# A change to a kernel

A Trainium2 kernel in Tile for eight cores. Each change is traced through the code before it is run; then its result is given, and at the end why.

## The inputs

From the reference program:

~~~python
kernel_name = 'mk_cond_resid_d1_seqx_r2_f433bc'
~~~

The reference program's inputs, by name, type and shape, before any split over the cores:

~~~text
x: bfloat16 [16, 512, 512]
cond_1024: bfloat16 [16, 512]
L0_cond_position: bfloat16 [512, 8, 2]
L0_cond_mod_w: bfloat16 [512, 1536]
L0_cond_mod_b: bfloat16 [1536]
L0_cond_w_qkv: bfloat16 [512, 1536]
L0_cond_w_out: bfloat16 [512, 512]
L0_cond_q_norm_w: bfloat16 [32]
L0_cond_k_norm_w: bfloat16 [32]
~~~

## The kernel

This version passes the check below.

~~~python
import concourse.bass as bass
import concourse.tile as tile
from concourse import mybir
from concourse.masks import make_identity
BF, F16, F32 = mybir.dt.bfloat16, mybir.dt.float16, mybir.dt.float32
ALU = mybir.AluOpType
ACTF = mybir.ActivationFunctionType
AX = mybir.AxisListType
EPS = 1e-6
MS = 1.0
MESH = ("core_a", "core_b", "hbm")
def input_shard_spec():
    return {"x": (MESH, None, None), "cond_1024": (MESH, None)}
def kernel(tc, ins, outs):
    nc = tc.nc
    x, cond = ins["x"], ins["cond_1024"]
    pos, mod_w, mod_b = ins["L0_cond_position"], ins["L0_cond_mod_w"], ins["L0_cond_mod_b"]
    w_qkv, w_out = ins["L0_cond_w_qkv"], ins["L0_cond_w_out"]
    qnw, knw = ins["L0_cond_q_norm_w"], ins["L0_cond_k_norm_w"]
    out = outs[0]
    groups = [list(range(8))]
    import contextlib
    with contextlib.ExitStack() as es:
        const = es.enter_context(tc.sbuf_pool(name="const", bufs=1))
        work = es.enter_context(tc.sbuf_pool(name="work", bufs=2))
        rp = es.enter_context(tc.sbuf_pool(name="rp", bufs=3))
        big = es.enter_context(tc.sbuf_pool(name="big", bufs=2))
        ps_g = es.enter_context(tc.psum_pool(name="ps_g", bufs=2))
        ps_s = es.enter_context(tc.psum_pool(name="ps_s", bufs=2))
        ps_t = es.enter_context(tc.psum_pool(name="ps_t", bufs=2))
        nc.scalar.preload_act_table_set("natural_log_exp_and_others")
        c_sb = const.tile([2, 512], BF, name="c_sb")
        nc.sync.dma_start(out=c_sb[:], in_=cond[:, :])
        wrow = const.tile([1, 64], BF, name="wrow")
        nc.scalar.dma_start(out=wrow[:, 0:32], in_=qnw[:].unsqueeze(0))
        nc.scalar.dma_start(out=wrow[:, 32:64], in_=knw[:].unsqueeze(0))
        x_sb = [const.tile([128, 4, 512], BF, name=f"x_sb{b}") for b in range(2)]
        nc.sync.dma_start(out=x_sb[0][:], in_=x[0].rearrange("(t p) d -> p t d", p=128))
        pos_sb = const.tile([128, 4, 8, 2], BF, name="pos_sb")
        nc.scalar.dma_start(out=pos_sb[:], in_=pos.rearrange("(t p) j c -> p t j c", p=128))
        mb_sb = const.tile([1, 1536], BF, name="mb_sb")
        nc.scalar.dma_start(out=mb_sb[:], in_=mod_b[:].unsqueeze(0))
        wq_v = w_qkv.rearrange("(k p) c -> p k c", p=128)
        mw_v = mod_w.rearrange("(k p) c -> p k c", p=128)
        wq_sb = [const.tile([128, 4, 2, 256], BF, name=f"wq_sb{h}") for h in range(2)]
        mw_ss = const.tile([128, 4, 1024], BF, name="mw_ss")
        mw_g = const.tile([128, 4, 512], BF, name="mw_g")
        wv_sb = const.tile([128, 4, 512], BF, name="wv_sb")
        wo_sb = const.tile([128, 4, 512], BF, name="wo_sb")
        for qk in range(2):
            nc.scalar.dma_start(out=wq_sb[0][:, :, qk, :], in_=wq_v[:, :, qk * 512:qk * 512 + 256])
        nc.sync.dma_start(out=mw_ss[:], in_=mw_v[:, :, 0:1024])
        nc.sync.dma_start(out=wv_sb[:], in_=wq_v[:, :, 1024:1536])
        for qk in range(2):
            nc.scalar.dma_start(out=wq_sb[1][:, :, qk, :], in_=wq_v[:, :, qk * 512 + 256:qk * 512 + 512])
        nc.sync.dma_start(out=x_sb[1][:], in_=x[1].rearrange("(t p) d -> p t d", p=128))
        nc.sync.dma_start(out=mw_g[:], in_=mw_v[:, :, 1024:1536])
        nc.sync.dma_start(out=wo_sb[:], in_=w_out.rearrange("(k p) c -> p k c", p=128))
        ident = const.tile([128, 128], F16, name="ident")
        make_identity(nc, ident[:])
        ones2 = const.tile([1, 128], BF, name="ones2")
        nc.vector.memset(ones2[:], 1.0)
        onesf = const.tile([1, 2], F16, name="onesf")
        nc.vector.memset(onesf[:], 1.0)
        eps_t = const.tile([128, 1], F32, name="eps_t")
        nc.vector.memset(eps_t[:], EPS)
        qkr = [const.tile([128, 2, 2, 64, 8], F16, name=f"qkr{t}") for t in range(4)]
        for t in range(4):
            nc.gpsimd.memset(qkr[t][:, :, :, 32:64, :].rearrange("p h i e m -> p (h i) (e m)"), 0.0)
            nc.gpsimd.memset(qkr[t][:, :, :, 32, 4:8], MS)
        vaug = [const.tile([128, 4, 16, 33], F16, name=f"vaug{b}") for b in range(2)]
        for b in range(2):
            nc.gpsimd.memset(vaug[b][:, :, :, 32:33], 1.0)
        w_ps = ps_g.tile([128, 2, 32], F32, name="g")
        nc.tensor.matmul(w_ps[:], lhsT=ones2[:], rhs=wrow[:].rearrange("o (a e) -> o a e", a=2), start=True, stop=True)
        wt = const.tile([128, 2, 32], F32, name="wt")
        nc.vector.tensor_scalar_mul(wt[:, 0, :], w_ps[:, 0, :], 32 ** -0.5)
        nc.vector.tensor_copy(wt[:, 1, :], w_ps[:, 1, :])
        ss = const.tile([128, 8, 2], F32, name="ss")
        sT = const.tile([128, 4, 2], F16, name="sT")
        def mod_path():
            cT_ps = ps_g.tile([128, 4, 2], F32, name="g")
            for k in range(4):
                nc.tensor.matmul(cT_ps[:, k, :], lhsT=c_sb[:, k * 128:(k + 1) * 128], rhs=ident[0:2, 0:2], start=True, stop=True)
            cT = const.tile([128, 8], F32, name="cT")
            nc.vector.tensor_copy(cT[:], cT_ps[:].rearrange("p k b -> p (k b)"))
            e_c = const.tile([128, 8], F32, name="e_c")
            nc.scalar.activation(out=e_c[:], in_=cT[:], func=ACTF.Exp, scale=-1.0)
            nc.vector.tensor_scalar_add(e_c[:], e_c[:], 1.0)
            nc.vector.reciprocal(e_c[:], e_c[:])
            nc.vector.tensor_mul(sT[:].rearrange("p k b -> p (k b)"), e_c[:], cT[:])
            ss_ps = ps_g.tile([128, 8, 2], F32, name="g")
            for c in range(8):
                for k in range(4):
                    nc.tensor.matmul(ss_ps[:, c, :], lhsT=mw_ss[:, k, c * 128:(c + 1) * 128], rhs=sT[:, k, :], start=(k == 0), stop=False)
                nc.tensor.matmul(ss_ps[:, c, :], lhsT=mb_sb[:, c * 128:(c + 1) * 128], rhs=onesf[:], start=False, stop=True)
            nc.vector.tensor_copy(ss[:, 0:4, :], ss_ps[:, 0:4, :])
            nc.vector.tensor_scalar_add(ss[:, 4:8, :], ss_ps[:, 4:8, :], 1.0)
        CA = const.tile([128, 4, 32, 16], F16, name="CA")
        SB = const.tile([128, 4, 16, 16], F16, name="SB")
        cas = const.tile([128, 4, 2, 32], F32, name="cas")
        sbs = const.tile([128, 4, 2, 16], F32, name="sbs")
        wn = const.tile([128, 2, 8], F32, name="wn")
        nc.vector.tensor_scalar_mul(wn[:], wt[:, :, 1:16:2], -1.0)
        for qk in range(2):
            for r in range(2):
                cosb = pos_sb[:, :, :, 0]
                sinb = pos_sb[:, :, :, 1]
                wb = wt[:, qk, r:16:2].unsqueeze(1).to_broadcast([128, 4, 8])
                nc.vector.tensor_mul(cas[:, :, qk, r:16:2], cosb, wb)
                wb2 = (wn[:, qk, :] if r == 0 else wt[:, qk, 0:16:2]).unsqueeze(1).to_broadcast([128, 4, 8])
                nc.vector.tensor_mul(sbs[:, :, qk, r:16:2], sinb, wb2)
            nc.gpsimd.tensor_copy(cas[:, :, qk, 16:32], wt[:, qk, 16:32].unsqueeze(1).to_broadcast([128, 4, 16]))
        for t in range(4):
            for qk in range(2):
                nc.gpsimd.tensor_copy(CA[:, t].rearrange("p e (i m) -> p e i m", i=2)[:, :, :, qk * 4:qk * 4 + 4],
                                      cas[:, t, qk, :].unsqueeze(2).unsqueeze(3).to_broadcast([128, 32, 2, 4]))
                nc.gpsimd.tensor_copy(SB[:, t].rearrange("p e (i m) -> p e i m", i=2)[:, :, :, qk * 4:qk * 4 + 4],
                                      sbs[:, t, qk, :].unsqueeze(2).unsqueeze(3).to_broadcast([128, 16, 2, 4]))
        V, G = nc.vector, nc.gpsimd
        wc = [const.tile([128, 4, 32, 2, 8], F16, name=f"wc{h}") for h in range(2)]
        wm = [const.tile([128, 4, 16], F32, name=f"wm{h}") for h in range(2)]
        def center_mean(h):
            for k in range(4):
                V.tensor_reduce(out=wm[h][:, k, :], in_=wq_sb[h][:, k].rearrange("p a (n e) -> p (a n) e", e=32), op=ALU.add, axis=AX.X)
                if k % 2:
                    yield
            V.tensor_scalar_mul(wm[h][:], wm[h][:], 1.0 / 32)
        def center_sub(h, k, eng):
            eng.tensor_tensor(
                out=wc[h][:, k],
                in0=wq_sb[h][:, k].rearrange("p a c -> p (a c)").rearrange("p (m i e) -> p e i m", i=2, e=32),
                in1=wm[h][:, k, :].rearrange("p (m i) -> p i m", i=2).unsqueeze(1).to_broadcast([128, 32, 2, 8]),
                op=ALU.subtract)
        def center1():
            yield from center_mean(1)
            for k in range(4):
                center_sub(1, k, G)
            yield
        hT = [const.tile([128, 4, 512], F16, name=f"hT{b}") for b in range(2)]
        LNS = {}
        def ln_stats(b):
            mv = work.tile([128, 4, 2], F32, name="mv")
            for t in range(4):
                st = work.tile([128, 6], F32, name="bst")
                V.bn_stats(out=st[:], in_=x_sb[b][:, t, :])
                V.bn_aggr(out=mv[:, t, :], in_=st[:])
                if t % 2:
                    yield
            rs = work.tile([128, 4], F32, name="rs")
            nc.scalar.activation(out=rs[:], in_=mv[:, :, 1], func=ACTF.Ln, bias=eps_t[:])
            nc.scalar.activation(out=rs[:], in_=rs[:], func=ACTF.Exp, scale=-0.5)
            LNS[b] = (mv, rs)
        def ln_xn(b, eng):
            mv, rs = LNS[b]
            xn = work.tile([128, 4, 512], F16, name="xn", bufs=1)
            for t in range(4):
                eng.tensor_scalar(out=xn[:, t, :], in0=x_sb[b][:, t, :], scalar1=mv[:, t, 0:1], scalar2=rs[:, t:t + 1], op0=ALU.subtract, op1=ALU.mult)
            LNS[b] = xn
        def ln_hT(b, act_ks):
            xn = LNS[b]
            for k in range(4):
                tp = ps_g.tile([128, 512], F16, name="g")
                for t in range(4):
                    nc.tensor.transpose(tp[:, t * 128:(t + 1) * 128], xn[:, t, k * 128:(k + 1) * 128], ident[:])
                if k in act_ks:
                    nc.scalar.activation(out=hT[b][:, k, :], in_=tp[:], func=ACTF.Identity, scale=ss[:, 4 + k, b:b + 1], bias=ss[:, k, b:b + 1])
                else:
                    V.tensor_scalar(out=hT[b][:, k, :], in0=tp[:], scalar1=ss[:, 4 + k, b:b + 1], scalar2=ss[:, k, b:b + 1], op0=ALU.mult, op1=ALU.add)
                yield
        def ln1():
            yield from ln_stats(1)
            yield
            ln_xn(1, G)
            yield
        def qk_rope(b, t, h, eng):
            ps = ps_g.tile([128, 512], F32, name="g")
            for k in range(4):
                nc.tensor.matmul(ps[:], lhsT=hT[b][:, k, t * 128:(t + 1) * 128], rhs=wc[h][:, k].rearrange("p e a n -> p (e a n)"), start=(k == 0), stop=(k == 3))
            qf = rp.tile([128, 32, 16], F16, name="qf")
            nc.scalar.copy(out=qf[:].rearrange("p e n -> p (e n)"), in_=ps[:])
            sq = rp.tile([128, 32, 16], BF, name="sq")
            nc.scalar.activation(out=sq[:].rearrange("p e n -> p (e n)"), in_=ps[:], func=ACTF.Square)
            t1 = rp.tile([128, 32, 16], F16, name="t1")
            t2 = rp.tile([128, 8, 2, 16], F16, name="t2")
            sbv = SB[:, t].rearrange("p (j r) n -> p j r n", r=2)
            qv = qf[:, 0:16, :].rearrange("p (j r) n -> p j r n", r=2)
            def rot():
                eng.tensor_mul(t1[:], qf[:], CA[:, t])
                for r in range(2):
                    eng.tensor_mul(t2[:, :, r, :], qv[:, :, 1 - r, :], sbv[:, :, r, :])
                eng.tensor_add(t1[:, 0:16, :], t1[:, 0:16, :], t2[:].rearrange("p j r n -> p (j r) n"))
            if eng is G:
                rot()
            yield
            n = 16
            cur = sq
            while n >= 1:
                nxt = rp.tile([128, n, 16], BF if n > 4 else F32, name=f"sq{n}")
                V.tensor_add(nxt[:], cur[:, 0:n, :], cur[:, n:2 * n, :])
                cur = nxt
                n //= 2
            yield
            rstd = rp.tile([128, 16], F16, name="rstd")
            lnv = rp.tile([128, 16], F32, name="lnv")
            nc.scalar.activation(out=lnv[:], in_=cur[:, 0, :], func=ACTF.Ln, bias=eps_t[:], scale=1.0 / 32)
            nc.scalar.activation(out=rstd[:], in_=lnv[:], func=ACTF.Exp, scale=-0.5)
            if eng is V:
                rot()
            yield
            eng.tensor_mul(qkr[t][:, h, :, 0:32, :], t1[:].rearrange("p e (i m) -> p i e m", i=2),
                           rstd[:].rearrange("p (i m) -> p i m", i=2).unsqueeze(2).to_broadcast([128, 2, 32, 8]))
            yield
        QK = {}
        def qk_T(b, h):
            for pp in range(2):
                for qk in range(2):
                    tl = big.tile([128, 2, 512], F16, name=f"T{h}{qk}{pp}")
                    tp = ps_g.tile([128, 2, 512], F16, name="g")
                    for i in range(2):
                        m = qk * 4 + pp * 2 + i
                        for t in range(4):
                            nc.tensor.transpose(
                                tp[:, i, t * 128:(t + 1) * 128],
                                qkr[t][:, h].rearrange("p i e m -> p (i e) m")[:, :, m],
                                ident[:])
                    V.tensor_copy(tl[:], tp[:])
                    for i in range(2):
                        QK[b, qk, h * 4 + pp * 2 + i] = (tl, i)
                    yield
        def v_proj(b):
            for t in range(4):
                ps = ps_g.tile([128, 512], F32, name="g")
                for k in range(4):
                    nc.tensor.matmul(ps[:], lhsT=hT[b][:, k, t * 128:(t + 1) * 128], rhs=wv_sb[:, k, :], start=(k == 0), stop=(k == 3))
                nc.scalar.copy(out=vaug[b][:, t, :, 0:32], in_=ps[:].rearrange("p (h e) -> p h e", e=32))
                yield
        wob = [const.tile([128, 4, 512], F16, name=f"wob{b}") for b in range(2)]
        def gate(b):
            srep = work.tile([128, 4, 128], F16, name="srep", bufs=1)
            G.tensor_copy(srep[:], sT[:, :, b:b + 1].to_broadcast([128, 4, 128]))
            yield
            ps = ps_g.tile([128, 512], F32, name="g")
            for k in range(4):
                nc.tensor.matmul(ps[:], lhsT=srep[:, k, :], rhs=mw_g[:, k, :], start=(k == 0), stop=False)
            nc.tensor.matmul(ps[:], lhsT=ones2[:], rhs=mb_sb[:, 1024:1536], start=False, stop=True)
            g = work.tile([128, 512], F32, name="gate", bufs=1)
            nc.scalar.copy(out=g[:], in_=ps[:])
            for k in range(4):
                G.tensor_mul(wob[b][:, k, :], wo_sb[:, k, :], g[:])
            yield
        osb = [const.tile([128, 4, 512], F16, name=f"osb{b}") for b in range(2)]
        def score_max(b, pr, qts):
            qT, qi = QK[b, 0, pr]
            kT, ki = QK[b, 1, pr]
            nq = len(qts)
            q0, W = qts[0] * 128, len(qts) * 128
            nm = rp.tile([128, 2, nq], F16, name=f"nm{nq}")
            for j, qt in enumerate(qts):
                s = ps_s.tile([128, 2, 512], F32, name="s")
                for i in range(2):
                    r = slice(64 * i, 64 * i + 64)
                    nc.tensor.matmul(s[:, i, :], lhsT=qT[r, qi, qt * 128:(qt + 1) * 128], rhs=kT[r, ki, :], start=True, stop=True)
                V.tensor_reduce(out=nm[:, :, j], in_=s[:], op=ALU.max, axis=AX.X, negate=True)
                if j < nq - 1:
                    yield
            yield
            mp = ps_g.tile([2 * nq, 128], F16, name="g")
            nc.tensor.transpose(mp[:], nm[:].rearrange("p i j -> p (i j)"), ident[:])
            mr = rp.tile([2 * nq, 128], F16, name=f"mr{nq}")
            nc.scalar.copy(out=mr[:], in_=mp[:])
            for i in range(2):
                nc.sync.dma_start(out=qT[64 * i + 32:64 * i + 33, qi, q0:q0 + W].rearrange("o (j p) -> o j p", p=128), in_=mr[i * nq:(i + 1) * nq, :])
            yield
        def probs_v(b, pr, qts):
            qT, qi = QK[b, 0, pr]
            kT, ki = QK[b, 1, pr]
            nq = len(qts)
            q0, W = qts[0] * 128, len(qts) * 128
            g = 512 // W
            PT = work.tile([128, 4, 2, 512], F16, name="PT")
            for k0 in range(0, 4, g):
                for i in range(2):
                    r = slice(64 * i, 64 * i + 64)
                    st = ps_t.tile([128, g, W], F32, name="st")
                    for u in range(g):
                        nc.tensor.matmul(st[:, u, :], lhsT=kT[r, ki, (k0 + u) * 128:(k0 + u + 1) * 128], rhs=qT[r, qi, q0:q0 + W], start=True, stop=True)
                    nc.scalar.activation(out=PT[:, k0:k0 + g, i, 0:W], in_=st[:], func=ACTF.Exp)
                if k0 + g < 4:
                    yield
            yield
            o = ps_g.tile([128, nq, 2, 33], F32, name="g")
            for j in range(nq):
                for i in range(2):
                    for kt in range(4):
                        nc.tensor.matmul(o[:, j, i, :], lhsT=PT[:, kt, i, j * 128:(j + 1) * 128], rhs=vaug[b][:, kt, pr * 2 + i, :], start=(kt == 0), stop=(kt == 3))
            rr = rp.tile([128, nq, 2], F32, name=f"rr{nq}")
            V.reciprocal(rr[:], o[:, :, :, 32])
            V.tensor_tensor(
                out=osb[b][:, qts[0]:qts[0] + nq, pr * 64:pr * 64 + 64].rearrange("p t (i e) -> p t i e", i=2),
                in0=o[:, :, :, 0:32], in1=rr[:].unsqueeze(3).to_broadcast([128, nq, 2, 32]), op=ALU.mult)
            yield
        def finish(b, qts):
            nq = len(qts)
            y = work.tile([128, nq, 512], BF, name=f"y{nq}", bufs=1)
            for j, t in enumerate(qts):
                tp = ps_g.tile([128, 4, 128], F16, name="g")
                for k in range(4):
                    nc.tensor.transpose(tp[:, k, :], osb[b][:, t, k * 128:(k + 1) * 128], ident[:])
                oT = work.tile([128, 4, 128], F16, name="oT")
                V.tensor_copy(oT[:], tp[:])
                yield
                ps = ps_g.tile([128, 512], F32, name="g")
                for k in range(4):
                    nc.tensor.matmul(ps[:], lhsT=oT[:, k, :], rhs=wob[b][:, k, :], start=(k == 0), stop=(k == 3))
                V.tensor_tensor(out=y[:, j, :], in0=ps[:], in1=x_sb[b][:, t, :], op=ALU.add)
                yield
            ev = big.tile([128, 8, nq, 512], BF, name="ev", bufs=1)
            with tc.collective(replica_groups=groups, shared_outs=[ev[:]], sems=1) as cc:
                (recv,) = cc.sems
                inc = cc.remote_dma_broadcast_einops(ev[:], y[:], remote_sem=recv, repeat="R p t f -> S p R t f")
                cc.wait_inc(recv, inc, acquire=[ev[:]])
            q0 = qts[0] * 128
            for j in range(nq):
                nc.sync.dma_start(
                    out=out[:, q0 + j * 128:q0 + (j + 1) * 128, :].rearrange("(r b) p d -> p b r d", b=2)[:, b],
                    in_=ev[:, :, j, :])
        ALL = [0, 1, 2, 3]
        def run(*gens):
            gens = list(gens)
            while gens:
                for g in list(gens):
                    if next(g, "end") == "end":
                        gens.remove(g)
        def chain(*gens):
            for g in gens:
                yield from g
        def stagger(*gens):
            live = []
            gens = list(gens)
            while gens or live:
                if gens:
                    live.append(gens.pop(0))
                for g in list(live):
                    if next(g, "end") == "end":
                        live.remove(g)
                yield
        ET = mybir.EngineType
        with tc.manual_schedule(engines={ET.PE, ET.Activation, ET.DVE}):
            run(ln_stats(0))
            mod_path()
            run(center_mean(0))
            ln_xn(0, V)
            run(ln_hT(0, (1, 3)))
            for k in range(4):
                center_sub(0, k, G if k == 3 else V)
            run(stagger(*[qk_rope(0, t, 0, V) for t in range(4)]))
            run(qk_T(0, 0))
            run(score_max(0, 0, ALL), v_proj(0))
            units = [(0, pr, ALL) for pr in range(8)] + [(1, pr, [0, 1, 2]) for pr in range(8)] + [(1, pr, [3]) for pr in range(8)]
            fill = {
                0: lambda: [chain(center1(), qk_rope(0, 0, 1, V))],
                1: lambda: [stagger(qk_rope(0, 1, 1, V), qk_rope(0, 2, 1, G))],
                2: lambda: [chain(qk_rope(0, 3, 1, V), qk_T(0, 1))],
                3: lambda: [chain(ln1(), ln_hT(1, (0, 1, 2, 3)))],
                4: lambda: [stagger(qk_rope(1, 0, 0, G), qk_rope(1, 1, 0, V))],
                5: lambda: [stagger(qk_rope(1, 2, 0, G), qk_rope(1, 3, 0, V)), gate(0)],
                6: lambda: [qk_T(1, 0)],
                7: lambda: [v_proj(1), qk_rope(1, 0, 1, G)],
                8: lambda: [stagger(qk_rope(1, 1, 1, V)), finish(0, [0, 1])],
                9: lambda: [stagger(qk_rope(1, 2, 1, G), qk_rope(1, 3, 1, V))],
                10: lambda: [qk_T(1, 1), finish(0, [2, 3])],
                11: lambda: [gate(1)],
                16: lambda: [chain(finish(1, [0, 1]), finish(1, [2]))],
            }
            for n in range(len(units)):
                gs = []
                if n + 1 < len(units):
                    gs.append(score_max(*units[n + 1]))
                gs.append(probs_v(*units[n]))
                gs += fill.get(n, lambda: [])()
                run(*gs)
            run(finish(1, [3]))
~~~

## The check

Each version is built for the chip and then run in the instruction-level simulator with its race detector on. The run must end, and the outputs must be finite and agree with the reference within bounds. A version can fail by a data race, a semaphore race, a deadlock, NaN or inf, wrong values, a read of memory that it has not written, or a refusal by the build. The simulator fills memory that was never written with NaN and refuses most reads of bytes that still belong to an earlier tile. Tile gives a tile its slot at its first write; tiles of one tag take their slots in the order in which the code first writes them, while other ready work may be reordered; a deadlock over slots is found when the kernel is built.

## Change 1, to the kernel above

~~~diff
--- before.py
+++ after.py
@@ -89,6 +89,7 @@
             nc.vector.tensor_scalar_add(e_c[:], e_c[:], 1.0)
             nc.vector.reciprocal(e_c[:], e_c[:])
             nc.vector.tensor_mul(sT[:].rearrange("p k b -> p (k b)"), e_c[:], cT[:])
+        def mod_ss():
             ss_ps = ps_g.tile([128, 8, 2], F32, name="g")
             for c in range(8):
                 for k in range(4):
@@ -101,30 +102,30 @@
         cas = const.tile([128, 4, 2, 32], F32, name="cas")
         sbs = const.tile([128, 4, 2, 16], F32, name="sbs")
         wn = const.tile([128, 2, 8], F32, name="wn")
-        nc.vector.tensor_scalar_mul(wn[:], wt[:, :, 1:16:2], -1.0)
-        for qk in range(2):
-            for r in range(2):
-                cosb = pos_sb[:, :, :, 0]
-                sinb = pos_sb[:, :, :, 1]
-                wb = wt[:, qk, r:16:2].unsqueeze(1).to_broadcast([128, 4, 8])
-                nc.vector.tensor_mul(cas[:, :, qk, r:16:2], cosb, wb)
-                wb2 = (wn[:, qk, :] if r == 0 else wt[:, qk, 0:16:2]).unsqueeze(1).to_broadcast([128, 4, 8])
-                nc.vector.tensor_mul(sbs[:, :, qk, r:16:2], sinb, wb2)
-            nc.gpsimd.tensor_copy(cas[:, :, qk, 16:32], wt[:, qk, 16:32].unsqueeze(1).to_broadcast([128, 4, 16]))
-        for t in range(4):
+        def tables():
+            nc.vector.tensor_scalar_mul(wn[:], wt[:, :, 1:16:2], -1.0)
             for qk in range(2):
-                nc.gpsimd.tensor_copy(CA[:, t].rearrange("p e (i m) -> p e i m", i=2)[:, :, :, qk * 4:qk * 4 + 4],
-                                      cas[:, t, qk, :].unsqueeze(2).unsqueeze(3).to_broadcast([128, 32, 2, 4]))
-                nc.gpsimd.tensor_copy(SB[:, t].rearrange("p e (i m) -> p e i m", i=2)[:, :, :, qk * 4:qk * 4 + 4],
-                                      sbs[:, t, qk, :].unsqueeze(2).unsqueeze(3).to_broadcast([128, 16, 2, 4]))
+                for r in range(2):
+                    cosb = pos_sb[:, :, :, 0]
+                    sinb = pos_sb[:, :, :, 1]
+                    wb = wt[:, qk, r:16:2].unsqueeze(1).to_broadcast([128, 4, 8])
+                    nc.vector.tensor_mul(cas[:, :, qk, r:16:2], cosb, wb)
+                    wb2 = (wn[:, qk, :] if r == 0 else wt[:, qk, 0:16:2]).unsqueeze(1).to_broadcast([128, 4, 8])
+                    nc.vector.tensor_mul(sbs[:, :, qk, r:16:2], sinb, wb2)
+                nc.gpsimd.tensor_copy(cas[:, :, qk, 16:32], wt[:, qk, 16:32].unsqueeze(1).to_broadcast([128, 4, 16]))
+            for t in range(4):
+                for qk in range(2):
+                    nc.gpsimd.tensor_copy(CA[:, t].rearrange("p e (i m) -> p e i m", i=2)[:, :, :, qk * 4:qk * 4 + 4],
+                                          cas[:, t, qk, :].unsqueeze(2).unsqueeze(3).to_broadcast([128, 32, 2, 4]))
+                    nc.gpsimd.tensor_copy(SB[:, t].rearrange("p e (i m) -> p e i m", i=2)[:, :, :, qk * 4:qk * 4 + 4],
+                                          sbs[:, t, qk, :].unsqueeze(2).unsqueeze(3).to_broadcast([128, 16, 2, 4]))
         V, G = nc.vector, nc.gpsimd
         wc = [const.tile([128, 4, 32, 2, 8], F16, name=f"wc{h}") for h in range(2)]
         wm = [const.tile([128, 4, 16], F32, name=f"wm{h}") for h in range(2)]
         def center_mean(h):
-            for k in range(4):
-                V.tensor_reduce(out=wm[h][:, k, :], in_=wq_sb[h][:, k].rearrange("p a (n e) -> p (a n) e", e=32), op=ALU.add, axis=AX.X)
-                if k % 2:
-                    yield
+            for qk in range(2):
+                V.tensor_reduce(out=wm[h][:, :, qk * 8:qk * 8 + 8], in_=wq_sb[h][:, :, qk, :].rearrange("p k (n e) -> p k n e", e=32), op=ALU.add, axis=AX.X)
+                yield
             V.tensor_scalar_mul(wm[h][:], wm[h][:], 1.0 / 32)
         def center_sub(h, k, eng):
             eng.tensor_tensor(
@@ -173,7 +174,7 @@
             yield
             ln_xn(1, G)
             yield
-        def qk_rope(b, t, h, eng):
+        def qk_rope(b, t, h, eng, gap=2):
             ps = ps_g.tile([128, 512], F32, name="g")
             for k in range(4):
                 nc.tensor.matmul(ps[:], lhsT=hT[b][:, k, t * 128:(t + 1) * 128], rhs=wc[h][:, k].rearrange("p e a n -> p (e a n)"), start=(k == 0), stop=(k == 3))
@@ -189,24 +190,20 @@
                 eng.tensor_mul(t1[:], qf[:], CA[:, t])
                 for r in range(2):
                     eng.tensor_mul(t2[:, :, r, :], qv[:, :, 1 - r, :], sbv[:, :, r, :])
+            def rot2():
                 eng.tensor_add(t1[:, 0:16, :], t1[:, 0:16, :], t2[:].rearrange("p j r n -> p (j r) n"))
-            if eng is G:
-                rot()
-            yield
-            n = 16
-            cur = sq
-            while n >= 1:
-                nxt = rp.tile([128, n, 16], BF if n > 4 else F32, name=f"sq{n}")
-                V.tensor_add(nxt[:], cur[:, 0:n, :], cur[:, n:2 * n, :])
-                cur = nxt
-                n //= 2
-            yield
+            for _ in range(gap):
+                yield
+            rot()
+            var = rp.tile([128, 16], F32, name="var")
+            V.tensor_reduce(out=var[:], in_=sq[:].rearrange("p e n -> p n e"), op=ALU.add, axis=AX.X)
+            rot2()
+            for _ in range(gap):
+                yield
             rstd = rp.tile([128, 16], F16, name="rstd")
             lnv = rp.tile([128, 16], F32, name="lnv")
-            nc.scalar.activation(out=lnv[:], in_=cur[:, 0, :], func=ACTF.Ln, bias=eps_t[:], scale=1.0 / 32)
+            nc.scalar.activation(out=lnv[:], in_=var[:], func=ACTF.Ln, bias=eps_t[:], scale=1.0 / 32)
             nc.scalar.activation(out=rstd[:], in_=lnv[:], func=ACTF.Exp, scale=-0.5)
-            if eng is V:
-                rot()
             yield
             eng.tensor_mul(qkr[t][:, h, :, 0:32, :], t1[:].rearrange("p e (i m) -> p i e m", i=2),
                            rstd[:].rearrange("p (i m) -> p i m", i=2).unsqueeze(2).to_broadcast([128, 2, 32, 8]))
@@ -250,56 +247,53 @@
                 G.tensor_mul(wob[b][:, k, :], wo_sb[:, k, :], g[:])
             yield
         osb = [const.tile([128, 4, 512], F16, name=f"osb{b}") for b in range(2)]
-        def score_max(b, pr, qts):
-            qT, qi = QK[b, 0, pr]
-            kT, ki = QK[b, 1, pr]
-            nq = len(qts)
-            q0, W = qts[0] * 128, len(qts) * 128
-            nm = rp.tile([128, 2, nq], F16, name=f"nm{nq}")
-            for j, qt in enumerate(qts):
+        class Unit:
+            def __init__(self, b, pr, qts):
+                self.b, self.pr, self.qts = b, pr, qts
+                self.nq = len(qts)
+                self.q0, self.W = qts[0] * 128, len(qts) * 128
+                self.g = 512 // self.W
+            def S(self, j):
+                if j == 0:
+                    (self.qT, self.qi), (self.kT, self.ki) = QK[self.b, 0, self.pr], QK[self.b, 1, self.pr]
+                    self.nm = rp.tile([128, 2, self.nq], F16, name=f"nm{self.nq}")
+                qt = self.qts[j]
                 s = ps_s.tile([128, 2, 512], F32, name="s")
                 for i in range(2):
                     r = slice(64 * i, 64 * i + 64)
-                    nc.tensor.matmul(s[:, i, :], lhsT=qT[r, qi, qt * 128:(qt + 1) * 128], rhs=kT[r, ki, :], start=True, stop=True)
-                V.tensor_reduce(out=nm[:, :, j], in_=s[:], op=ALU.max, axis=AX.X, negate=True)
-                if j < nq - 1:
-                    yield
-            yield
-            mp = ps_g.tile([2 * nq, 128], F16, name="g")
-            nc.tensor.transpose(mp[:], nm[:].rearrange("p i j -> p (i j)"), ident[:])
-            mr = rp.tile([2 * nq, 128], F16, name=f"mr{nq}")
-            nc.scalar.copy(out=mr[:], in_=mp[:])
-            for i in range(2):
-                nc.sync.dma_start(out=qT[64 * i + 32:64 * i + 33, qi, q0:q0 + W].rearrange("o (j p) -> o j p", p=128), in_=mr[i * nq:(i + 1) * nq, :])
-            yield
-        def probs_v(b, pr, qts):
-            qT, qi = QK[b, 0, pr]
-            kT, ki = QK[b, 1, pr]
-            nq = len(qts)
-            q0, W = qts[0] * 128, len(qts) * 128
-            g = 512 // W
-            PT = work.tile([128, 4, 2, 512], F16, name="PT")
-            for k0 in range(0, 4, g):
+                    nc.tensor.matmul(s[:, i, :], lhsT=self.qT[r, self.qi, qt * 128:(qt + 1) * 128], rhs=self.kT[r, self.ki, :], start=True, stop=True)
+                V.tensor_reduce(out=self.nm[:, :, j], in_=s[:], op=ALU.max, axis=AX.X, negate=True)
+            def M(self):
+                nq = self.nq
+                mp = ps_g.tile([2 * nq, 128], F16, name="g")
+                nc.tensor.transpose(mp[:], self.nm[:].rearrange("p i j -> p (i j)"), ident[:])
+                mr = rp.tile([2 * nq, 128], F16, name=f"mr{nq}")
+                nc.scalar.copy(out=mr[:], in_=mp[:])
+                for i in range(2):
+                    nc.sync.dma_start(out=self.qT[64 * i + 32:64 * i + 33, self.qi, self.q0:self.q0 + self.W].rearrange("o (j p) -> o j p", p=128), in_=mr[i * nq:(i + 1) * nq, :])
+            def E(self, n):
+                g, W, q0 = self.g, self.W, self.q0
+                if n == 0:
+                    self.PT = work.tile([128, 4, 2, 512], F16, name="PT")
+                k0 = n * g
                 for i in range(2):
                     r = slice(64 * i, 64 * i + 64)
                     st = ps_t.tile([128, g, W], F32, name="st")
                     for u in range(g):
-                        nc.tensor.matmul(st[:, u, :], lhsT=kT[r, ki, (k0 + u) * 128:(k0 + u + 1) * 128], rhs=qT[r, qi, q0:q0 + W], start=True, stop=True)
-                    nc.scalar.activation(out=PT[:, k0:k0 + g, i, 0:W], in_=st[:], func=ACTF.Exp)
-                if k0 + g < 4:
-                    yield
-            yield
-            o = ps_g.tile([128, nq, 2, 33], F32, name="g")
-            for j in range(nq):
-                for i in range(2):
-                    for kt in range(4):
-                        nc.tensor.matmul(o[:, j, i, :], lhsT=PT[:, kt, i, j * 128:(j + 1) * 128], rhs=vaug[b][:, kt, pr * 2 + i, :], start=(kt == 0), stop=(kt == 3))
-            rr = rp.tile([128, nq, 2], F32, name=f"rr{nq}")
-            V.reciprocal(rr[:], o[:, :, :, 32])
-            V.tensor_tensor(
-                out=osb[b][:, qts[0]:qts[0] + nq, pr * 64:pr * 64 + 64].rearrange("p t (i e) -> p t i e", i=2),
-                in0=o[:, :, :, 0:32], in1=rr[:].unsqueeze(3).to_broadcast([128, nq, 2, 32]), op=ALU.mult)
-            yield
+                        nc.tensor.matmul(st[:, u, :], lhsT=self.kT[r, self.ki, (k0 + u) * 128:(k0 + u + 1) * 128], rhs=self.qT[r, self.qi, q0:q0 + W], start=True, stop=True)
+                    nc.scalar.activation(out=self.PT[:, k0:k0 + g, i, 0:W], in_=st[:], func=ACTF.Exp)
+            def PV(self):
+                nq = self.nq
+                o = ps_g.tile([128, nq, 2, 33], F32, name="g")
+                for j in range(nq):
+                    for i in range(2):
+                        for kt in range(4):
+                            nc.tensor.matmul(o[:, j, i, :], lhsT=self.PT[:, kt, i, j * 128:(j + 1) * 128], rhs=vaug[self.b][:, kt, self.pr * 2 + i, :], start=(kt == 0), stop=(kt == 3))
+                rr = rp.tile([128, nq, 2], F32, name=f"rr{nq}")
+                V.reciprocal(rr[:], o[:, :, :, 32])
+                V.tensor_tensor(
+                    out=osb[self.b][:, self.qts[0]:self.qts[0] + nq, self.pr * 64:self.pr * 64 + 64].rearrange("p t (i e) -> p t i e", i=2),
+                    in0=o[:, :, :, 0:32], in1=rr[:].unsqueeze(3).to_broadcast([128, nq, 2, 32]), op=ALU.mult)
         def finish(b, qts):
             nq = len(qts)
             y = work.tile([128, nq, 512], BF, name=f"y{nq}", bufs=1)
@@ -345,39 +339,72 @@
                     if next(g, "end") == "end":
                         live.remove(g)
                 yield
+        def every(k, *gens):
+            live, gens, n = [], list(gens), 0
+            while gens or live:
+                if gens and n % k == 0:
+                    live.append(gens.pop(0))
+                n += 1
+                for g in list(live):
+                    if next(g, "end") == "end":
+                        live.remove(g)
+                yield
+        def delay(n, gen):
+            for _ in range(n):
+                yield
+            yield from gen
+        units = [Unit(0, pr, ALL) for pr in range(8)]
+        for qts in ([0, 1], [2], [3]):
+            units += [Unit(1, pr, qts) for pr in range(8)]
+        fills = {
+            0: lambda: chain(every(2, *[qk_rope(0, t, 1, G) for t in range(4)]), qk_T(0, 1)),
+            1: lambda: chain(ln1(), delay(2, ln_hT(1, (0, 1, 2, 3)))),
+            19: lambda: gate(0),
+            12: lambda: chain(every(3, *[qk_rope(1, t, 0, G) for t in range(4)]), qk_T(1, 0)),
+            22: lambda: chain(every(2, *[qk_rope(1, t, 1, V if t == 3 else G) for t in range(4)]), qk_T(1, 1)),
+            34: lambda: v_proj(1),
+            42: lambda: chain(finish(0, [0, 1]), gate(1), finish(0, [2, 3])),
+        }
         ET = mybir.EngineType
         with tc.manual_schedule(engines={ET.PE, ET.Activation, ET.DVE}):
+            mod_path()
             run(ln_stats(0))
-            mod_path()
-            run(center_mean(0))
+            tables()
             ln_xn(0, V)
-            run(ln_hT(0, (1, 3)))
+            mod_ss()
+            run(center_mean(0), ln_hT(0, (1, 3)))
             for k in range(4):
                 center_sub(0, k, G if k == 3 else V)
-            run(stagger(*[qk_rope(0, t, 0, V) for t in range(4)]))
-            run(qk_T(0, 0))
-            run(score_max(0, 0, ALL), v_proj(0))
-            units = [(0, pr, ALL) for pr in range(8)] + [(1, pr, [0, 1, 2]) for pr in range(8)] + [(1, pr, [3]) for pr in range(8)]
-            fill = {
-                0: lambda: [chain(center1(), qk_rope(0, 0, 1, V))],
-                1: lambda: [stagger(qk_rope(0, 1, 1, V), qk_rope(0, 2, 1, G))],
-                2: lambda: [chain(qk_rope(0, 3, 1, V), qk_T(0, 1))],
-                3: lambda: [chain(ln1(), ln_hT(1, (0, 1, 2, 3)))],
-                4: lambda: [stagger(qk_rope(1, 0, 0, G), qk_rope(1, 1, 0, V))],
-                5: lambda: [stagger(qk_rope(1, 2, 0, G), qk_rope(1, 3, 0, V)), gate(0)],
-                6: lambda: [qk_T(1, 0)],
-                7: lambda: [v_proj(1), qk_rope(1, 0, 1, G)],
-                8: lambda: [stagger(qk_rope(1, 1, 1, V)), finish(0, [0, 1])],
-                9: lambda: [stagger(qk_rope(1, 2, 1, G), qk_rope(1, 3, 1, V))],
-                10: lambda: [qk_T(1, 1), finish(0, [2, 3])],
-                11: lambda: [gate(1)],
-                16: lambda: [chain(finish(1, [0, 1]), finish(1, [2]))],
-            }
-            for n in range(len(units)):
-                gs = []
-                if n + 1 < len(units):
-                    gs.append(score_max(*units[n + 1]))
-                gs.append(probs_v(*units[n]))
-                gs += fill.get(n, lambda: [])()
-                run(*gs)
-            run(finish(1, [3]))
+            run(every(1, *[qk_rope(0, t, 0, G if t == 1 else V, gap=1) for t in range(4)]), delay(2, center1()))
+            qt0 = qk_T(0, 0)
+            next(qt0)
+            next(qt0)
+            run(delay(1, qt0), v_proj(0))
+            idx = 0
+            sched = {}
+            for u, un in enumerate(units):
+                for j in range(un.nq):
+                    sched.setdefault(idx, [[], [], [], []])[3].append(lambda un=un, j=j: un.S(j))
+                    idx += 1
+                last = idx - 1
+                nE = 4 // un.g
+                sched.setdefault(last + 2, [[], [], [], []])[0].append(lambda un=un: un.M())
+                for n in range(nE):
+                    sched.setdefault(last + 4 + n * un.nq // nE, [[], [], [], []])[2].append(lambda un=un, n=n: un.E(n))
+                pvi = last + 4 + un.nq + 1
+                sched.setdefault(pvi, [[], [], [], []])[1].append(lambda un=un, u=u: (un.PV(), done.append(u)))
+            done = []
+            live = []
+            fin = {15: [0, 1], 23: [2], 31: [3]}
+            for i in range(max(sched) + 1):
+                if i in fills:
+                    live.append(fills[i]())
+                for grp in [sched.get(i, [[], [], [], []])[q] for q in (0, 3, 1, 2)]:
+                    for f in grp:
+                        f()
+                for u in [u for u in fin if u in done]:
+                    live.append(finish(1, fin.pop(u)))
+                for g in list(live):
+                    if next(g, "end") == "end":
+                        live.remove(g)
+            run(*live)
~~~

### Trace

1. The diff, in order.
 - `mod_path` splits: `mod_ss` takes over `ss_ps` (tag `g`) and `ss`.
 - `tables()` wraps the writes of `wn`, `cas`, `sbs`, `CA`, `SB`.
 - `center_mean` reduces per `qk` over `[128,4,8,32]` into `wm`.
 - `qk_rope` gets `gap`; `rot`/`rot2` split; one `var` reduce replaces the `sq{n}` tree.
 - `score_max`/`probs_v` become `Unit.S/M/E/PV` (tags `nm*`, `s`, `mr*`, `st`, `PT`, `o` on `g`, `rr*`).
 - `every`, `delay`, `fills`, and a step table `sched` (run order M, S, PV, E, then `live`) replace the unit loop.

2. Setup order. `mod_path()` writes `sT`; `tables()` runs before any rope; `mod_ss()` reads `sT` and writes `ss` before `ln_hT(0,...)`. `run(center_mean(0), ln_hT(...))` exhausts both before `center_sub(0,...)`. `center1` is exhausted in the run before the step loop, so `wc[1]` exists for fill 0. Every writer precedes its reader.

3. `center_mean`: the input `wq_sb[h][:, :, qk, :]` is `[128,4,256]`, viewed as k, n=8, e=32; the output `wm[h][:, :, qk*8:qk*8+8]` is `[128,4,8]`. The old flat index was a*8+n, the same column. bf16 into F32 on VectorE along the free axis is legal.

4. `qk_rope`: `sq[:].rearrange("p e n -> p n e")` reduces 32 values at stride 16 into F32 `var[128,16]`; `lnv` uses 1/32 as before. The old tree summed rows cur[0:n]+cur[n:2n], the same sum with more bf16 rounding. GpSimd gets only SBUF operands (`qf`, `CA`, `SB`, `t1`, `t2`, `rstd`, `qkr`); the Trainium skill's PSUM page bars it from PSUM, and `ps` is read by `nc.scalar` alone.

5. Is `QK` filled before `S(0)` looks it up in Python? With gap=2 a rope has 6 yields and ends on its 7th `next`.
 - Fill 0: `every(2)` starts ropes at 0,2,4,6; the last ends at 12. `qk_T(0,1)` runs at 13,14,15,16. Unit 4 starts at 16 and needs pr 4, stored at 13 and 14; unit 6 starts at 24.
 - Fill 12: starts 12,15,18,21, last end 27; `qk_T(1,0)` at 28..31. Unit 8 starts at 32, one step later.
 - Fill 22: ropes end at 34; `qk_T(1,1)` at 35..38. Unit 12 starts at 40.
 No KeyError arises.

6. Other producers. `ln1` takes steps 1..4, the delay 5 and 6, `ln_hT(1)` 7..10; the first rope of batch 1 is at 12. `v_proj(1)` covers 34..37; the first batch 1 `PV` is at 40 (unit 8, last=33, 33+4+2+1). `gate(0)` runs at 19,20 and `finish(0,[0,1])` at 42, after `PV` of unit 7 at 40. `gate(1)` lands at 46,47. `finish(1,[0,1])` is appended at 54, after `PV` of unit 15. `qkr[t][:,1]` is rewritten from 27, after its transposes at 13..16.

7. Does the row-32 overwrite stay correct? `S` reads `qT` columns with row 32 still 0; `M` at last+2 DMAs the negated maxima there, only in q0:q0+W; `E` at last+4 reads them. Units [0,1], [2], [3] of one pr own disjoint columns, so a later `S` still sees zeros in its own. The DMA follows the `S` matmuls through `nm` and `mp`, and its arrival before `E` is a tile dependency on `qT`.

8. Rope slots, `rp` bufs=3. `t1` lives from start+2 to start+5. Around the overlap: fill 12's last 23–26, fill 22's first 24–27, second 26–29. At 26 the older generator runs first in `live` and finishes its `qkr` multiply before the new `t1`. Three suffice. `qf` and `sq` live two steps; `var` is similar. With gap=1 in the prologue, rope 3 writes `t1` at 4, rope 0 releases at 3.

9. `PT`, `work` bufs=2. With nq=4, E runs at last+4..+7 and PV at last+9; the next unit's E starts at last+8, two live. The seam: unit 7 (last 31) E 35..38, PV 40; unit 8 E 37,38, PV 40; unit 9 (last 35) E 39,40. At 39 a third `PT` is first written before `PV` of unit 7 is issued. Does that lock?

10. Follow the engines. At 39, `M` of unit 10 comes first and its ScalarE copy precedes the exp, so its `g` slot can drain. Unit 9's two `st` tiles take both `ps_t` slots on TensorE, whose earlier exps precede. ScalarE then waits for `PT` of unit 7. TensorE's next work is `S` of unit 12 (drained by VectorE) and `PV(7)`: its `PT` is fully written, its `o` has a `g` slot, and it needs nothing from ScalarE's blocked exp. There is no `M` at 40, and at 39 `qk_T` and `v_proj` have ended. `PV(7)` completes, the slot returns, and E(9,1) comes after it in code. A stall, not a cycle.

11. The second seam: unit 15 (last 47) E 51,52, PV 54; unit 16 E 52, PV 54; unit 17 E 53. ScalarE blocks at 53 until `PV(15)`. Here `M` of unit 20 sits ahead of it at 54, its copy queued behind the blocked exp, so `mp` holds one of the two `g` slots. Is the other free? At 53 the only `g` tile is `mp` of unit 19, copied before the exp; `finish(0,[2,3])` ended at 52, and `finish(1,[0,1])` joins only after E at 54. So `o` of unit 15 gets the second slot, its matmuls release `PT(15)`, and the exp goes on. In the nq=1 steady state, PV(u) at s+6 precedes E(u+2) in the same step. Closed.

12. Remaining tags. `nm4` overlaps two units; `nm1` spans s to s+2 with M before S, three slots. `srep`, `gate`, `xn` uses do not overlap. `y2` is used at 42, 48 and 54, each after the previous collective was traced. `ev` keeps bufs=1 and the same five collectives in one order on every core. `done` is bound before any lambda calls it; step 69 appends `finish(1,[3])` and `run(*live)` drains it. PSUM bank counts are unchanged: 2+4+2 banks. The two row tiles of `S` write separate banks of `s`; those of `E` write separate `st` tiles, as the skill's PSUM page demands for row tiles.

13. Weighing: no read precedes its writer and no numeric path changes beyond a better sum. The riskiest new access is the third `PT` at 39 and 53, closed by `PV(7)` and `PV(15)` being reachable on TensorE without the blocked ScalarE work. The residue is that this relies on each listed engine keeping its own order, not one shared order. The forecast is a pass.

Verdict before the run: it passes the check (chance of passing: 80 in 100).

### Result

The version passed the check.

## Why change 1 passed

A near version read memory that it had not written, or went out of bounds:

~~~text
concourse.bass_interp.WorkerFailure: Worker process crashed during simulation: 1 (exit code 1), 2 (exit code 1), 3 (exit code 1), 4 (exit code 1), 5 (exit code 1), 6 (exit code 1), 7 (exit code 1), 8 (exit code 1)
Worker 1 raised RuntimeError: Attempt to read data for sbuf tensor hT1_187 (id: 41) accessed memory that's uninitialized
(The other workers' errors are in this exception's `raised`, and on stderr.)
~~~

From that version to this one:

~~~diff
--- before.py
+++ after.py
@@ -359,5 +359,6 @@
         fills = {
             0: lambda: chain(every(2, *[qk_rope(0, t, 1, G) for t in range(4)]), qk_T(0, 1)),
-            6: lambda: chain(ln1(), delay(2, ln_hT(1, (0, 1, 2, 3))), gate(0)),
+            1: lambda: chain(ln1(), delay(2, ln_hT(1, (0, 1, 2, 3)))),
+            19: lambda: gate(0),
             12: lambda: chain(every(3, *[qk_rope(1, t, 0, G) for t in range(4)]), qk_T(1, 0)),
             22: lambda: chain(every(2, *[qk_rope(1, t, 1, V if t == 3 else G) for t in range(4)]), qk_T(1, 1)),
~~~

What the near version breaks is the batch 1 LayerNorm output `hT[1]`. The first `qk_rope(1, 0, 0, G)` multiplies all four slices `hT[b][:, k, ...]` as soon as fill 12 enters `live`, so all four must already be traced.

In the passing version `1: lambda: chain(ln1(), delay(2, ln_hT(1, (0, 1, 2, 3))))` takes four steps for `ln1` (1 to 4), two for `delay` (5, 6) and one for each k (7 to 10). Step 10 is before 12, so every slice has a writer.

The near version starts the same chain at step 6: `ln1` at 6 to 9, `delay` at 10 and 11, `ln_hT` at 12 to 15. At step 12 that generator, being older in `live`, writes only k=0; the rope then reads k=1, 2 and 3 before any write in program order. Tile derives a dependency from earlier writes, so no wait exists. The message names `hT1_187` as uninitialized, which fits; the exact reading matmul is likely the k=1 one of that rope.

The deciding rule comes from the code: a generator's consumer must be traced after its producer. Moving `gate(0)` to 19 leaves it ahead of `finish(0, [0, 1])` at 42.

On a chip. No chip run of this version is shown, and a pass in the simulator leaves that open.

The trace in hindsight. The forecast was right. Step 6 decided it: "`ln_hT(1)` 7..10; the first rope of batch 1 is at 12". Recounting gives the same steps. The stalls of steps 9 to 11, a third `PT` first written at 39 and at 53, recount correctly, and the pass settles that no slot deadlock is found and that the `qT` row overwrite gives accepted values. The last step ranked the `PT` stall as riskiest and did not single out the two-step margin on `hT[1]`, the order that the near version broke; the `QK` entries of unit 4 (stored by 14, read at 16) have the same margin. No step rests on left-out lines.

To carry over. When work is moved into generators advanced one step at a time, count the yields to the producer's last write and compare that step with the consumer's first read, since a read traced first gets no dependency.
